# A change to a kernel

A Trainium2 kernel in raw Bass. Each change is traced through the code before it is run; then its result is given, and at the end why.

## The inputs

From the reference program:

~~~python
kernel_name = 'mk_flamingo_gated_d2_seqx_r4_af06a6'
~~~

The reference program's inputs, by name, type and shape:

~~~text
x: float32 [2, 1024, 256]
ctx_2048: float32 [2, 77, 512]
mask_BxS2_if0: int32 [2, 77]
g_xattn: float32 [2]
g_ffn: float32 [2]
L0_xattn_W_in: float32 [256, 256]
L0_xattn_b_in: float32 [256]
L0_xattn_g_res: float32 [256]
L0_xattn_g_init: float32 [512]
L0_ffn_Wr: float32 [256, 8]
L0_ffn_br: float32 [8]
L0_ffn_W1: float32 [8, 256, 1024]
L0_ffn_b1: float32 [8, 1024]
L0_ffn_W2: float32 [8, 1024, 256]
L0_ffn_b2: float32 [8, 256]
L1_xattn_w_qkv: float32 [768, 256]
L1_xattn_w_proj: float32 [256, 256]
L1_xattn_b_proj: float32 [256]
L1_ffn_gate_w: float32 [32, 256]
L1_ffn_w1: float32 [32, 256, 192]
L1_ffn_w3: float32 [32, 256, 192]
L1_ffn_w2: float32 [32, 192, 256]
L1_ffn_e_bias: float32 [32]
~~~

## The kernel

This version passes the check below. Parts that the changes do not touch are left out, as marked.

~~~python
from contextlib import ExitStack, contextmanager
import numpy as np
import concourse.bass as bass
from concourse import mybir
F32 = mybir.dt.float32
BF16 = mybir.dt.bfloat16
F16 = mybir.dt.float16
U32 = mybir.dt.uint32
I32 = mybir.dt.int32
ALU = mybir.AluOpType
ACT = mybir.ActivationFunctionType
AX = mybir.AxisListType
P = 128
B, S, D = 2, 1024, 256
DK = D // P
NTOK = B * S
NTILE = NTOK // P
# ... lines 18 to 20 left out
E0, K0, H0 = 8, 2, 1024
HK0 = H0 // P
E1, K1, I1 = 32, 4, 192
NT0 = (NTOK * K0 - E0) // P + E0
NT1 = (NTOK * K1 - E1) // P + E1
RING0, RING1 = 4, 4
# ... lines 27 to 59 left out
class Chain:
    def __init__(self, eng, sem, carrier=None):
        self.eng, self.sem, self.base, self.k, self.it, self.per, self.carrier = eng, sem, 0, 0, None, 0, carrier
    def __call__(self, ins):
        self.k += 1
        ins.then_inc(self.sem, 1)
        at = self.base + self.k
        self.eng.wait_ge(self.sem, at if self.it is None else self.it * self.per + at)
        if self.carrier is not None:
            self.eng.sem_inc(self.carrier, 1)
    @contextmanager
    def turns(self, it, per, times):
        self.base, self.k, self.it, self.per = self.base + self.k, 0, it, per
        yield
        assert self.k == per, (self.k, per)
        self.base, self.k, self.it = self.base + per * times, 0, None
# ... lines 76 to 94 left out
def make_env(nc, ctx, a, out):
# ... lines 96 to 99 left out
    e.used = []
    def new_semaphore(name):
        e.used.append(nc.alloc_semaphore(name=name))
        return e.used[-1]
    e.sem = new_semaphore
    e.w0_in, e.w2_in = (ctx.enter_context(nc.semaphore(n)) for n in ("w0_in", "w2_in"))
    e.x = sb("x_resident", [P, NTILE, D])
    e.arena = sb("arena", [P, ARENA // 4])
    e.scr = sb("scratch", [P, NTILE * D])
    e.ident = sb("ident", [P, P])
    e.identb = sb("identb", [P, P], BF16)
    e.not_earlier = sb("not_earlier", [P, P], BF16)
    e.onesb = sb("onesb", [P, P], BF16)
    e.iota = sb("iota", [P, P])
    e.iota_p = sb("iota_p", [P, 1])
    e.stats = sb("stats", [P, NTILE, 6])
    e.mean = sb("mean", [P, NTILE])
    e.rstd = sb("rstd", [P, NTILE])
    e.shift = sb("shift", [P, NTILE])
    e.var = sb("var", [P, NTILE])
    e.ve = sb("ve", [P, NTILE])
    e.std = sb("std", [P, NTILE])
    e.tmp = sb("ln_tmp", [P, 4, NTILE])
    e.tg = sb("tanh_gates", [P, 4])
    e.ebias = sb("ebias", [P, E1])
    e.expert = sb("expert", [1, P], I32)
    e.token_u = sb("token_u", [P, NT1 + RING1], U32)
    e.row_u = sb("row_u", [P, NT0], U32)
    e.slot_u = sb("slot_u", [P, NTILE, K1], U32)
    e.gate = sb("gate", [P, NTILE, K1])
    e.xg = sb("xg", [P, RING1, D])
    e.ysb = sb("ysb", [P, RING1, D])
    e.tcol = sb("tcol", [P, RING1], U32)
    e.rcol = sb("rcol", [P, RING1], U32)
    e.bin = sb("b_in", [P, D])
    e.small = sb("small", [P, P])
    e.ps = ctx.enter_context(nc.psum_tensor("ps", [P, 8, HB], F32))
    def dram(name, shape, dt=F32):
        return nc.dram_tensor(name, shape, dt, kind="Internal").ap()
    e.xn = [dram("xn0", [NTOK, D]), dram("xn1", [NTOK, D])]
    e.y = [dram("y0", [NTOK * K0 + P, D]), dram("y1", [NT1 * P, D])]
    e.qp = dram("q_parts", [3, D, NTOK], BF16)
    e.kp = dram("k_parts", [3, D, B, KEYS], BF16)
    def carve(off, shape, dt=F32, base=e.arena):
        n = int(np.prod(shape))
        words = n * (2 if dt in (BF16, F16) else 4) // 4
        v = base[:].rearrange("p a b -> p (a b)") if len(base.shape) == 3 else base[:]
        v = v[:, off // 4: off // 4 + words]
        if dt != F32:
            v = v.bitcast(dt)
        if len(shape) == 2:
            v = v.rearrange("p (a b) -> p a b", b=shape[1])
        if len(shape) == 3:
            v = v.rearrange("p (a b c) -> p a b c", b=shape[1], c=shape[2])
        if len(shape) == 4:
            v = v.rearrange("p (a b c d) -> p a b c d", b=shape[1], c=shape[2], d=shape[3])
        return v
    e.carve = carve
    e.w1 = carve(W1_0, [2, DK, H0])
    e.w2 = carve(W2_0, [E0, HK0, D])
    e.w2b = carve(W2_1, [E1, 2, D])
    e.w13 = carve(W13_1, [RING1, DK, 2 * I1])
    e.raw = Memory()
    e.raw.wqkv = carve(RAW0, [6, D])
    e.raw.wproj = carve(RAW0 + 6 * D * 4, [DK, D])
    e.raw.gate = carve(RAW0 + (6 + DK) * D * 4, [D])
    e.raw.b1 = carve(RAW0 + (7 + DK) * D * 4, [P])
    o = e.b2_at = ARENA0_END
    e.b2bc = carve(o, [E0, D]); o += E0 * D * 4
    e.wqkv_at = o
    e.wqkvT = carve(o, [DK, 3 * D]); o += DK * 3 * D * 4
    e.ctx = carve(o, [B, CD])[0:CL]; o += B * CD * 4
    e.b1T = carve(o, [E0 * HK0]); o += E0 * HK0 * 4
    e.wr = carve(o, [DK, E0]); o += DK * E0 * 4
    e.br = carve(o, [E0]); o += E0 * 4
    e.free0 = o
    e.dep = carve(o, [B, D]); o += B * D * 4
    e.plug = carve(o, [NTOK], BF16); o += NTOK * 2
# ... lines 178 to 184 left out
def prepare(e):
    nc, a, ps = e.nc, e.a, e.ps
    sem = e.sem
# ... lines 188 to 192 left out
    pool_step, dve_step = sem("prep_pool_step"), sem("prep_dve_step")
# ... lines 194 to 197 left out
    def buf(shape, dt=F32):
        size = int(np.prod(shape)) * (2 if dt == BF16 else 4)
        for part in room:
            if part[1] + size <= part[2]:
                part[1] += size
                return e.carve(part[1] - size, shape, dt, base=part[0])
        raise ValueError("no room for " + str(shape))
# ... lines 205 to 217 left out
    begun = e.ysb[:].rearrange("p a b -> p (a b)").bitcast(BF16).rearrange("p (b t) -> p b t", b=B)[0:CL]
# ... lines 219 to 222 left out
    same = ps[0:CL, TRB, 0:BC].rearrange("p (b q) -> p b q", b=B)
    turn = []
# ... lines 225 to 231 left out
    with nc.Block() as block:
# ... lines 233 to 252 left out
        def _(pool):
            ch = Chain(pool, pool_step)
# ... lines 255 to 258 left out
            g.affine_select(out=tri, in_=tri, compare_op=ALU.is_ge, fill=0.0, base=0, pattern=[[1, CL]], channel_multiplier=-1)
            g.affine_select(out=earlier, in_=earlier, compare_op=ALU.is_gt, fill=0.0, base=0, pattern=[[-1, CL]], channel_multiplier=1)
            g.iota(iota_t, pattern=[[1, S]], base=0, channel_multiplier=0, allow_small_or_imprecise_dtypes=True)
# ... lines 262 to 264 left out
            g.affine_select(out=e.ident[:], in_=e.ident[:], compare_op=ALU.not_equal, fill=1.0, base=0, pattern=[[-1, P]], channel_multiplier=1).then_inc(ident_set, 1)
            for k, w in enumerate(decay):
                ch(g.affine_select(out=tdec, in_=tdec, compare_op=ALU.not_equal, fill=w, base=-k, pattern=[[1, CL]], channel_multiplier=-1))
            pool.sem_inc(decay_set, 1)
# ... lines 269 to 272 left out
            g.affine_select(out=e.identb[:], in_=e.identb[:], compare_op=ALU.not_equal, fill=1.0, base=0, pattern=[[-1, P]], channel_multiplier=1)
            g.affine_select(out=e.not_earlier[:], in_=e.not_earlier[:], compare_op=ALU.is_gt, fill=-1.0, base=0, pattern=[[1, P]], channel_multiplier=-1)
            g.iota(e.iota[:], pattern=[[1, P]], base=0, channel_multiplier=0, allow_small_or_imprecise_dtypes=True)
            g.iota(e.iota_p[:], pattern=[[0, 1]], base=0, channel_multiplier=1, allow_small_or_imprecise_dtypes=True)
# ... lines 277 to 318 left out
        def _(dve):
# ... lines 320 to 336 left out
            for b in range(B):
                v.scalar_tensor_tensor(same[:, b, :], bidx[:, b * CL:(b + 1) * CL], bidx[:, BC + b:BC + b + 1], earlier, ALU.is_equal, ALU.mult)
            ch(v.tensor_scalar(inside, bidx[:, BC:BC + B], 0.0, None, ALU.is_ge))
            ch(v.tensor_reduce(copies, same, AX.X, ALU.add))
            ch(v.scalar_tensor_tensor(counts, copies, 0.0, inside, ALU.is_equal, ALU.mult))
# ... lines 342 to 388 left out
    turn, raw = [], e.raw
# ... lines 390 to 410 left out
def mix_and_score(e):
    nc, ps, sem = e.nc, e.ps, e.sem
# ... lines 413 to 418 left out
    U, R = 4, 8
# ... lines 420 to 423 left out
    xn = e.carve(0, [U, D], base=e.scr)
    xT = e.carve(U * D * 4, [2, DK, P], base=e.scr)
    oh = e.carve(U * D * 4 + 2 * D * 4, [U, P], base=e.scr)
    zT = e.carve(U * D * 4 + 2 * D * 4 + U * P * 4, [2, DK, P], base=e.scr)
    zn = e.carve(ZN_AT, [R, D])
    e.logits = e.carve(LOGITS_AT, [NTILE, E0], base=e.scr)
    STEPS_ALL = NTILE + BEHIND + LAG
    with nc.Block() as block:
# ... lines 432 to 442 left out
        def _(dve):
# ... lines 444 to 448 left out
            def patch(i):
                v.tensor_scalar(oh[0:CL, i % U, :], e.plug[0:CL, i * P:(i + 1) * P], e.iota_p[0:CL, :], None, ALU.is_equal).then_inc(oh_ready, 1)
# ... lines 451 to 547 left out
def route(e, layer):
    nc, ps, sem = e.nc, e.ps, e.sem
    ne, kk, nt = ((E0, K0, NT0), (E1, K1, NT1))[layer]
    nm = f"ro{layer}_"
    step, act_in, act_out, pool_step = (sem(nm + n) for n in ("step", "act_in", "act_out", "pool_step"))
    mask_ready, rank_raw, first_ready, first_raw, parts_ready = (sem(nm + n) for n in ("mask", "rank_raw", "first", "first_raw", "parts"))
    off_ready, row_ready, col_ready, pick_used, token_raw = (sem(nm + n) for n in ("off_ready", "row_ready", "col_ready", "pick_used", "token_raw"))
    tr_raw = sem(nm + "tr_raw")
    TRB = 4
    ring = RING1 * D * 4
    free = [[e.scr, 0, LOGITS_AT], [e.scr, LOGITS_AT + NTILE * ne * 4, NTILE * D * 4], [e.xg, 0, ring], [e.ysb, 0, ring]]
    def buf(shape, dt=F32):
        size = int(np.prod(shape)) * (2 if dt in (BF16, F16) else 4)
        for part in free:
            if part[1] + size <= part[2]:
                part[1] += size
                return e.carve(part[1] - size, shape, dt, base=part[0])
        raise ValueError("no room for " + str(shape))
    def flat(ap):
        return ap.rearrange("p a b -> p (a b)")
    N, NQ = NTILE * ne, NTILE * kk
    W, WA = 4, (1, 2)
    TURNS = NQ // W
    place = buf([NTILE, ne]); work = buf([NTILE, ne])
    upto_i = buf([ne, NTILE]); carry = buf([ne, NTILE])
    assert layer == 0 or free[0][1] >= E1_SCRATCH
    chosen = buf([kk, NTILE, ne], BF16)
    sel, sig = (e.logits, None) if layer == 0 else (place, e.logits)
    e.chosen, e.sig = chosen, sig
    maskb = buf([NTILE, ne], BF16)
    top = buf([NTILE, 8]); topi = buf([NTILE, 8]).bitcast(U32); topf = top
    tiles_i = buf([ne]).bitcast(I32); tiles = buf([ne]); upto = buf([ne]); start = buf([ne]); below = buf([ne])
    first = buf([1])
    slot = buf([NTILE, kk]); slot_i = buf([NTILE, kk]).bitcast(I32)
    part_i = buf([NTILE, kk]).bitcast(I32); part = buf([NTILE, kk]); minus_part = buf([NTILE, kk])
    tile_i = part_i; tile_f = buf([NTILE, kk])
    row1 = buf([NTILE, kk]); minus_row1 = buf([NTILE, kk])
    choice_rows = NTOK if layer == 0 else 0
    spare = buf([1])
    w = buf([NTILE, kk]); tot = buf([NTILE])
    row_i = buf([nt]).bitcast(I32); none = buf([nt]) if layer == 0 else None
    if layer == 0:
        row_is, col_is, off = ([buf([W, n]) for _ in range(2)] for n in (P, nt, P))
    else:
        row_is = [flat(place).bitcast(F16)[:, n * W * P:(n + 1) * W * P].rearrange("p (w c) -> p w c", c=P) for n in range(2)]
        col_is = [flat(upto_i).bitcast(F16)[:, n * W * nt:(n + 1) * W * nt].rearrange("p (w c) -> p w c", c=nt) for n in range(2)]
        off = [flat(work)[:, n * 2 * P:(n + 1) * 2 * P].rearrange("p (w c) -> p w c", c=P) for n in range(2)]
    def rows_before(t):
        return t // 2 * sum(WA) + t % 2 * WA[0]
    def bc(ap, n):
        return ap.unsqueeze(2).broadcast_to([P, ap.shape[1], n])
    with nc.Block() as block:
        @block.gpsimd
        def _(pool):
            g_ = nc.gpsimd
            g_.iota(row1, pattern=[[P, NTILE], [choice_rows, kk]], base=1, channel_multiplier=1, allow_small_or_imprecise_dtypes=True)
            g_.iota(minus_row1, pattern=[[-P, NTILE], [-choice_rows, kk]], base=-1, channel_multiplier=-1, allow_small_or_imprecise_dtypes=True)
            g_.iota(spare, pattern=[[0, 1]], base=NTOK * kk + 1, channel_multiplier=1, allow_small_or_imprecise_dtypes=True).then_inc(pool_step, 1)
        if layer == 0:
            @block.sync
            def _(sp):
                for ex in range(W2_EARLY, E0):
                    load_w2_first(e, sp, ex)
                load_b2(e, sp)
        @block.scalar
        def _(act):
            act.wait_ge(act_in, 1)
            if layer == 0:
                nc.scalar.activation(w, w, ACT.Exp).then_inc(act_out, 1)
            else:
                nc.scalar.activation(sig, e.logits, ACT.Exp, scale=-1.0).then_inc(act_out, 1)
            if layer == 0:
                act.wait_ge(tr_raw, 1)
                nc.scalar.activation(e.b1T, ps[:, TRB, 0:E0 * HK0], ACT.Copy)
            act.wait_ge(parts_ready, 1)
            mf = minus_part.rearrange("p i k -> p (i k)")
            act.wait_ge(pool_step, 1)
            rf, mrf = flat(row1), flat(minus_row1)
            for t in range(TURNS):
                for u in range(WA[t % 2]):
                    if t >= 2:
                        act.wait_ge(row_ready, rows_before(t - 2) + u + 1)
                    q = t * W + u
                    nc.scalar.activation(off[t % 2][:, u, :], e.iota[:], ACT.Abs, bias=mf[:, q:q + 1]).then_inc(off_ready, 1)
                for u in range(WA[t % 2]):
                    act.wait_ge(off_ready, rows_before(t) + u + 1)
                    if t >= 2:
                        act.wait_ge(pick_used, (t - 2) * W + u + 1)
                    q = t * W + u
                    nc.scalar.activation(row_is[t % 2][:, u, :], off[t % 2][:, u, :], ACT.Relu, bias=rf[:, q:q + 1], scale=mrf[:, q:q + 1]).then_inc(row_ready, 1)
        @block.vector
        def _(dve):
# ... lines 640 to 653 left out
            if layer == 0:
                ch(v.tensor_tensor(w, top[:, :, 0:kk], bc(top[:, :, 0], kk), ALU.subtract))
                v.engine_nop().then_inc(act_in, 1)
            ch(v.tensor_copy(topf, topi))
            for k in range(kk):
                v.tensor_tensor(chosen[:, k], e.iota[:, 0:ne].unsqueeze(1).broadcast_to([P, NTILE, ne]), bc(topf[:, :, k], ne), ALU.is_equal)
            ch(v.memset(tot, 0.0))
            for k in range(1, kk - 1):
                ch(v.tensor_tensor(maskb, maskb if k > 1 else chosen[:, 0], chosen[:, k], ALU.add))
            v.tensor_tensor(maskb, maskb if kk > 2 else chosen[:, 0], chosen[:, kk - 1], ALU.add).then_inc(mask_ready, 1)
            if layer == 0:
# ... lines 665 to 667 left out
                ch(v.scalar_tensor_tensor(e.gate[:, :, 0:kk], w, e.tg[:, 2:3], bc(tot, kk), ALU.mult, ALU.mult))
# ... lines 669 to 674 left out
            ch(v.tensor_scalar(tiles_i, tiles_i, 7, None, ALU.logical_shift_right))
            v.memset(below, 1.0)
            ch(v.tensor_copy(tiles, tiles_i))
            ch(v.tensor_tensor_scan(upto, below, tiles, 0.0, ALU.mult, ALU.add))
            ch(v.tensor_tensor(start, upto, tiles, ALU.subtract))
            ch(v.tensor_tensor(place, ps[:, 0, 0:N].rearrange("p (i e) -> p i e", e=ne), upto_i.rearrange("p e i -> p i e"), ALU.add))
            ch(v.scalar_tensor_tensor(place, start.unsqueeze(1).broadcast_to([P, NTILE, ne]), float(P), place, ALU.mult, ALU.add))
            for k in range(kk):
                ch(v.tensor_tensor(work, chosen[:, k], place, ALU.mult))
                ch(v.tensor_reduce(slot[:, :, k], work, AX.X, ALU.add))
            ch(v.tensor_copy(slot_i, slot))
            if layer == 1:
                v.tensor_copy(e.slot_u[:], slot)
            ch(v.tensor_scalar(part_i, slot_i, P - 1, None, ALU.bitwise_and))
            v.tensor_copy(part, part_i)
            ch(v.tensor_scalar(minus_part, part_i, -1.0, None, ALU.mult))
            v.engine_nop().then_inc(parts_ready, 1)
            ch(v.tensor_scalar(tile_i, slot_i, 7, None, ALU.logical_shift_right))
            ch(v.tensor_copy(tile_f, tile_i))
            dve.wait_ge(pool_step, 1)
            pf, tf, rf = (z.rearrange("p i k -> p (i k)") for z in (part, tile_f, row1))
            for t in range(TURNS):
                q = t * W
                if t >= 2:
                    dve.wait_ge(pick_used, q - W)
                v.tensor_tensor(col_is[t % 2], e.iota[:, 0:nt].unsqueeze(1).broadcast_to([P, W, nt]), bc(tf[:, q:q + W], nt), ALU.is_equal).then_inc(col_ready, 1)
                for u in range(WA[t % 2], W):
                    v.tensor_scalar(row_is[t % 2][:, u, :], e.iota[:], pf[:, q + u:q + u + 1], rf[:, q + u:q + u + 1], ALU.is_equal, ALU.mult).then_inc(col_ready, 1)
            ch(v.tensor_scalar(below, upto, e.iota_p[:], None, ALU.is_le))
            ch(v.tensor_reduce(first, below, AX.X, ALU.add))
            v.tensor_scalar(first, first, float(ne - 1), None, ALU.min).then_inc(first_ready, 1)
            dve.wait_ge(token_raw, 1)
            row = ps[:, 3, 0:nt]
            if layer == 0:
                v.tensor_scalar(none, row, 0.0, spare, ALU.is_equal, ALU.mult)
            ch(v.tensor_scalar(row_i, row, -1.0, None, ALU.add))
            if layer == 0:
                v.scalar_tensor_tensor(e.row_u[:], none, -1.0, row, ALU.add, ALU.add)
            v.tensor_scalar(e.token_u[:, 0:nt].bitcast(I32), row_i, NTOK - 1, None, ALU.bitwise_and)
            dve.wait_ge(first_raw, 1)
            v.tensor_copy(e.expert[0:1, :], ps[0:1, 2, 0:P])
        @block.tensor
        def _(pe):
            if layer == 0:
                nc.tensor.transpose(ps[:, TRB, 0:E0 * HK0], e.raw.b1[0:E0 * HK0, :], e.ident[0:E0 * HK0, 0:E0 * HK0]).then_inc(tr_raw, 1)
            pe.wait_ge(mask_ready, 1)
            m = maskb.rearrange("p i e -> p (i e)")
            nc.tensor.matmul(ps[:, 0, 0:N], e.not_earlier[:], m, start=True, stop=True).then_inc(rank_raw, 1)
            nc.tensor.matmul(ps[:, 1, 0:N], e.onesb[:], m, start=True, stop=True).then_inc(rank_raw, 1)
            for t in range(TURNS):
                for u in range(W):
                    made = t * W - rows_before(t) + t
                    if u < WA[t % 2]:
                        pe.wait_ge(row_ready, rows_before(t) + u + 1)
                        pe.wait_ge(col_ready, made + 1)
                    else:
                        pe.wait_ge(col_ready, made + 1 + u - WA[t % 2] + 1)
                    end = t == TURNS - 1 and u == W - 1
                    ins = nc.tensor.matmul(ps[:, 3, 0:nt], row_is[t % 2][:, u, :], col_is[t % 2][:, u, :], start=t == 0 and u == 0, stop=end)
                    ins.then_inc(token_raw if end else pick_used, 1)
            pe.wait_ge(first_ready, 1)
            nc.tensor.transpose(ps[0:1, 2, 0:P], first, e.ident[:]).then_inc(first_raw, 1)
def move_tiles0(e, pool, gathered, tcol_ready, y_ready, y_stored):
    nt, ring = NT0, RING0
    carrier = e.sem("ga0_carrier")
    LAG = 2 + ring
    def gather(j, r):
        pool.wait_ge(tcol_ready, j + 1)
        pool.sem_inc(carrier, 1)
        pool.indirect_dma_start(out=e.xg[:, r, :], out_offset=None, in_=e.xn[0],
                                in_offset=bass.IndirectOffsetOnAxis(ap=e.tcol[:, r:r + 1], axis=0)).then_inc(gathered[r], 16)
    def scatter(j, r):
        if isinstance(j, int) and j < 0:
# ... lines 748 to 758 stand in the diff
        scatter(j - LAG, (j - LAG) % ring)
    turns = (nt - head) // ring
    with pool.Fori(0, turns) as t:
        for u in range(ring):
            gather(t * ring + (head + u), u)
            scatter(t * ring + (head + u - LAG), (u - LAG) % ring)
    for j in range(head + turns * ring, nt + LAG):
        if j < nt:
            gather(j, j % ring)
        scatter(j - LAG, (j - LAG) % ring)
def gather_tiles1(e, block, gathered, tcol_ready):
    nt, ring = NT1, RING1
    carrier = e.sem("ga1_carrier")
    @block.gpsimd
    def _(pool):
        def gather(j, r):
            pool.wait_ge(tcol_ready, j + 1)
            pool.sem_inc(carrier, 1)
            pool.indirect_dma_start(out=e.xg[:, r, :], out_offset=None, in_=e.xn[1],
                                    in_offset=bass.IndirectOffsetOnAxis(ap=e.tcol[:, r:r + 1], axis=0)).then_inc(gathered[r], 16)
        for j in range(ring):
            gather(j, j)
        turns = (nt - ring) // ring
        with pool.Fori(0, turns) as t:
            for u in range(ring):
                gather(t * ring + (ring + u), u)
        for j in range(ring + turns * ring, nt):
            gather(j, j % ring)
def token_column(e, dve, j, r, ready):
    e.nc.vector.tensor_copy(e.tcol[:, r:r + 1], e.token_u[:, bass.ds(j, 1)]).then_inc(ready, 1)
def experts0_to_attention(e):
    nc, ps, sem = e.nc, e.ps, e.sem
    gathered = [sem(f"e0_gathered{r}") for r in range(RING0)]
# ... lines 792 to 798 stand in the diff
    w1 = e.w1
    HALF = HK0 // 2
    XB, HB0, YB = 0, 1, 5
    def at_least(j, n):
        return not isinstance(j, int) or j >= n
    def chunk(r, k):
        return ps[:, HB0 + r % 2 * 2 + k // HALF, (k % HALF) * P:(k % HALF + 1) * P]
    project = combine_and_project(e, y_ready, y_stored)
    attention = attend(e, project)
    with nc.Block() as block:
        @block.gpsimd
        def _(pool):
            move_tiles0(e, pool, gathered, tcol_ready, y_ready, y_stored)
            project.gpsimd(pool)
            attention.gpsimd(pool)
        @block.sync
        def _(sp):
            def body(j, r, turn, first, last):
                ex = sp.value_load(e.expert[0:1, bass.ds(j, 1)], min_val=0, max_val=E0 - 1)
                if at_least(j, 2):
                    sp.wait_ge(h_raw, j * 2 - 2)
                sp.dma_start(w1[:, r % 2], e.a["L0_ffn_W1"][bass.ds(ex, 1)].rearrange("e (k p) h -> p (e k) h", p=P)).then_inc(w1_in[r % 2], 16)
            tile_loop(sp, NT0, RING0, body)
            project.sync(sp)
            attention.sync(sp)
        @block.tensor
        def _(pe):
            pe.wait_ge(e.w0_in, 16 * (E0 + 1))
            def expert(j):
                return pe.value_load(e.expert[0:1, bass.ds(j, 1)], min_val=0, max_val=E0 - 1)
            def turn_x(j, r, turn):
                pe.wait_ge(gathered[r], turn * 16 + 16)
# ... lines 831 to 833 left out
            def up(j, r, turn):
                pe.wait_ge(w1_in[r % 2], turn * (RING0 // 2 * 16) + (r // 2 + 1) * 16)
# ... lines 836 to 852 left out
            def body(j, r, turn, first, last):
                up(j, r, turn)
                if not last:
                    turn_x(j + 1, (r + 1) % RING0, turn + (r + 1) // RING0)
                if not first:
                    down(j - 1, (r - 1) % RING0)
            turn_x(0, 0, 0)
            tile_loop(pe, NT0, RING0, body)
            down(NT0 - 1, (NT0 - 1) % RING0)
            project.tensor(pe)
            attention.tensor(pe)
        @block.scalar
        def _(act):
            def copy_x(j, r):
                act.wait_ge(x_turned, j + 1)
                nc.scalar.activation(xT[:, r % 2].rearrange("p k t -> p (k t)"), ps[:, XB, 0:D], ACT.Copy).then_inc(xT_ready, 1)
            def body(j, r, turn, first, last):
                if not last:
                    copy_x(j + 1, (r + 1) % RING0)
                ex = act.value_load(e.expert[0:1, bass.ds(j, 1)], min_val=0, max_val=E0 - 1)
                act.wait_ge(h_raw, j * 2 + 1)
                if at_least(j, 2):
                    act.wait_ge(y_raw, j - 1)
                for k in range(HALF):
                    nc.scalar.activation(hT[:, r % 2, k, :], chunk(r, k), ACT.Relu, bias=e.b1T[:, bass.ds(ex * HK0 + k, 1)]).then_inc(low_ready, 1)
            copy_x(0, 0)
            tile_loop(act, NT0, RING0, body)
            project.scalar(act)
            attention.scalar(act)
        @block.vector
        def _(dve):
            v = nc.vector
# ... lines 885 to 891 stand in the diff
            def next_column(j, r):
                if not isinstance(j, int) or j + RING0 < NT0:
                    dve.wait_ge(x_turned, j + 1)
                    token_column(e, dve, j + RING0, r, tcol_ready)
            def body(j, r, turn, first, last):
                ex = dve.value_load(e.expert[0:1, bass.ds(j, 1)], min_val=0, max_val=E0 - 1)
                dve.wait_ge(h_raw, j * 2 + 2)
                if at_least(j, 2):
                    dve.wait_ge(y_raw, j - 1)
                for k in range(HALF, HK0):
                    v.tensor_scalar(hT[:, r % 2, k, :], chunk(r, k), e.b1T[:, bass.ds(ex * HK0 + k, 1)], 0.0, ALU.add, ALU.max).then_inc(high_ready, 1)
                if not last:
                    next_column(j + 1, (r + 1) % RING0)
                if not first:
                    out(j - 1, (r - 1) % RING0, turn if r else turn - 1, isinstance(j, int) and j <= RING0)
            for j in range(RING0):
                token_column(e, dve, j, j, tcol_ready)
            next_column(0, 0)
            tile_loop(dve, NT0, RING0, body)
            out(NT0 - 1, (NT0 - 1) % RING0, (NT0 - 1) // RING0, False)
            project.vector(dve)
            attention.vector(dve)
def experts1(e):
    nc, ps, sem = e.nc, e.ps, e.sem
    gathered = [sem(f"e1_gathered{r}") for r in range(RING1)]
    w13_in = [sem(f"e1_w13_in{r}") for r in range(RING1)]
    x_turned, xT_ready = sem("e1_x_turned"), sem("e1_xT_ready")
    gu_raw, silu_ready, h_ready = sem("e1_gu_raw"), sem("e1_silu_ready"), sem("e1_h_ready")
    y_raw, y_ready, tcol_ready = sem("e1_y_raw"), sem("e1_y_ready"), sem("e1_tcol_ready")
    y_stored = [sem(f"e1_y_stored{r}") for r in range(RING1)]
    o = 0
    xT = e.carve(o, [2, DK, P], base=e.scr); o += 2 * DK * P * 4
    silu = e.carve(o, [2, 2, P], base=e.scr); o += 2 * 2 * P * 4
    hT = e.carve(o, [2, 2, P], base=e.scr); o += 2 * 2 * P * 4
# ... lines 926 to 930 left out
    def at_least(j, n):
        return not isinstance(j, int) or j >= n
    def before(j, n):
        return not isinstance(j, int) or j < n
    with nc.Block() as block:
        gather_tiles1(e, block, gathered, tcol_ready)
        @block.sync
        def _(sp):
# ... lines 939 to 944 left out
            def store(j, r):
                sp.wait_ge(y_ready, j + 1)
                sp.dma_start(e.y[1][bass.ds(j * P, P), :], e.ysb[:, r, :]).then_inc(y_stored[r], 16)
# ... lines 948 to 953 left out
            turns = (NT1 - LAG_Y) // RING1
# ... lines 955 to 957 left out
            for j in range(LAG_Y + turns * RING1, NT1):
                body(j, j % RING1, None, False, False)
            for j in range(NT1 - LAG_Y, NT1):
                store(j, j % RING1)
            for r in range(RING1):
                sp.wait_ge(y_stored[r], 16 * ((NT1 - 1 - r) // RING1 + 1))
        @block.tensor
        def _(pe):
# ... lines 966 to 986 left out
            def body(j, r, turn, first, last):
# ... lines 988 to 990 left out
                if isinstance(j, int) and j == 2:
# ... lines 992 to 994 left out
                if before(j, NT1 - 2):
# ... lines 996 to 998 left out
            tile_loop(pe, NT1, RING1, body)
            for j in (NT1 - 2, NT1 - 1):
                down(j, j % RING1)
        @block.scalar
        def _(act):
# ... lines 1004 to 1008 left out
            def body(j, r, turn, first, last):
# ... lines 1010 to 1015 left out
                if before(j, NT1 - 2):
# ... lines 1017 to 1019 left out
            tile_loop(act, NT1, RING1, body)
        @block.vector
        def _(dve):
            v = nc.vector
            def out(j, r, turn):
                if at_least(j, RING1):
                    dve.wait_ge(y_stored[r], turn * 16)
                dve.wait_ge(y_raw, j + 1)
                v.tensor_copy(e.ysb[:, r, :], ps[:, YB + r % 2, 0:D]).then_inc(y_ready, 1)
            def next_column(j, r):
                if not isinstance(j, int) or j + RING1 < NT1:
# ... lines 1031 to 1047 left out
            tile_loop(dve, NT1, RING1, body)
            for j in (NT1 - 2, NT1 - 1):
                out(j, j % RING1, j // RING1)
def combine1(e):
    nc, sem = e.nc, e.sem
    kk = K1
    got = [sem(f"co1_got{i}") for i in range(NTILE)]
    step, added, stored, weight_step = sem("co1_step"), sem("co1_added"), sem("co1_stored"), sem("co1_weight_step")
    yg = e.carve(0, [NTILE, kk, D])
    o = NTILE * kk * D * 4
    scores = e.carve(o, [kk, NTILE * E1]); o += kk * NTILE * E1 * 4
    w = e.carve(o, [NTILE, kk]); o += NTILE * kk * 4
    tot = e.carve(o, [NTILE])
    with nc.Block() as block:
        @block.gpsimd
        def _(pool):
            for i in range(NTILE):
                for k in range(kk):
                    pool.indirect_dma_start(out=yg[:, i, k, :], out_offset=None, in_=e.y[1],
                                            in_offset=bass.IndirectOffsetOnAxis(ap=e.slot_u[:, i, k:k + 1], axis=0)).then_inc(got[i], 16)
        @block.vector
        def _(dve):
            v = nc.vector
            ch = Chain(dve, weight_step)
            for k in range(kk):
                ins = v.tensor_tensor(scores[:, k].rearrange("p (i e) -> p i e", e=E1), e.chosen[:, k], e.sig, ALU.mult)
            ch(ins)
            for k in range(kk):
# ... lines 1076 to 1079 left out
            ch(v.scalar_tensor_tensor(e.gate[:], w, e.tg[:, 3:4], tot.unsqueeze(2).broadcast_to([P, NTILE, kk]), ALU.mult, ALU.mult))
            for i in range(NTILE):
                for k in range(kk):
                    if k == 0:
                        dve.wait_ge(got[i], 16 * kk)
                    else:
                        dve.wait_ge(step, i * (kk - 1) + k)
                    v.scalar_tensor_tensor(e.x[:, i, :], yg[:, i, k, :], e.gate[:, i, k:k + 1], e.x[:, i, :],
                                           ALU.mult, ALU.add).then_inc(step if k < kk - 1 else added, 1)
# ... lines 1089 to 1095 left out
def attention_buffers(e):
    def place(start, end):
        at = [start]
        def buf(shape, dt=F32):
            got = e.carve(at[0], shape, dt)
            at[0] += int(np.prod(shape)) * (2 if dt in (BF16, F16) else 4)
            assert at[0] <= end, (at[0], end)
            return got
# ... lines 1104 to 1110 left out
    buf = place(v_at, e.b2_at)
    e.xn_a = buf([4, D]); e.xT_a = buf([2, DK, HB]); e.parts = [buf([4, 3, HB], BF16), e.carve(0, [4, 3, HB], BF16, base=e.scr)]; e.left = buf([4, HB])
    buf = place(v_at, e.b2_at)
# ... lines 1114 to 1118 left out
    buf = place(e.wqkv_at, k_at)
    e.prob = [buf([GH, HB]), prob1]
    e.mx = buf([2 * GH, TPB // 2, 3]).rearrange("p (c h) t k -> p c h t k", c=2); e.row_max = buf([GH, TPB // 2]); e.neg_all = buf([P], BF16); e.rest = buf([GH, TPB // 2]); e.negT = buf([P], BF16)
    e.neg = e.neg_all[:, 0:3 * GH * TPB // 2].rearrange("p (n h t) -> p n h t", n=3, h=GH)
    e.rec = buf([TPB // 2, GH])
    e.sums = buf([TPB // 2, GH, HD + 1])
    e.att = e.carve(0, [NTILE, D], base=e.scr)
def combine_and_project(e, y_ready, y_stored):
    nc, ps, sem, a = e.nc, e.ps, e.sem, e.a
    step, var_ready, std_ready, shift_ready = (sem("qkv_" + n) for n in ("step", "var", "std", "shift"))
    xn_ready, xT_raw, xT_ready, v_raw, v_done = (sem("qkv_" + n) for n in ("xn_ready", "xT_raw", "xT_ready", "v_raw", "v_done"))
    unit_raw, part0, left1, part1, unit_done = (sem("qkv_" + n) for n in ("unit_raw", "part0", "left1", "part1", "unit_done"))
    stored = e.qkv_stored = [[sem(f"qkv_stored{n}_{u}") for u in range(4)] for n in range(2)]
    e.loaded = [sem(f"at_loaded{u}") for u in range(2)]
    e.q2_loaded = [sem(f"at_q2_loaded{u}") for u in range(2)]
    e.unit_done = unit_done
    U = 4
    CH = NTOK // HB
    kp = e.kp.rearrange("c (k p) b t -> k p b c t", p=P)
    SCALE = (float(HD) ** -0.5, 1.0)
    XB, VB, UB = 0, 2, 4
    kk = K0
    got = [sem(f"qkv_got{i}") for i in range(NTILE)]
    summed, added = sem("qkv_summed"), sem("qkv_added")
    yg = e.carve(YG0, [NTILE, kk, D])
    wturn = later_turns(e)
    w_raw, w_done = sem("qkv_w_raw"), sem("qkv_w_done")
    NTR = 4
    def gpsimd(pool):
        def third_parts(c, w):
            for n in range(4):
                pool.wait_ge(part1, (c + 1) * 4 + n + 1)
                nc.gpsimd.tensor_tensor(e.parts[c % 2][:, n, 2, 0:w], e.left[:, n, 0:w], e.parts[c % 2][:, n, 1, 0:w], ALU.subtract).then_inc(unit_done, 1)
        third_parts(-1, CL)
# ... lines 1153 to 1159 stand in the diff
        for n in range(4):
            sp.wait_ge(unit_done, n + 1)
            sp.dma_start(kp[n % DK, :, n // DK, :, 0:CL], e.parts[1][:, n, :, 0:CL]).then_inc(stored[1][n], 16)
        for c in range(CH - 1):
            store_chunk(e, sp, c)
            if (c + 1) * HB == S:
                for n in range(4):
                    sp.wait_ge(stored[0][n], 16 * (c // 2 + 1))
                    sp.wait_ge(stored[1][n], 16 * (1 + (c + 1) // 2))
                load_group(e, sp, 0, 0)
    def tensor(pe):
        for n, (src, rows, dst) in enumerate(wturn):
            if n >= NTR:
                pe.wait_ge(w_done, n - NTR + 1)
            nc.tensor.transpose(ps[:, XB + n % NTR, 0:rows], src, e.ident[0:rows, 0:rows]).then_inc(w_raw, 1)
        pe.wait_ge(w_done, len(wturn))
        pe.wait_ge(y_ready, NT0)
        for n in range(4):
            nc.tensor.transpose(ps[:, UB + n, 0:CL], e.ctx[:, n // DK, (n % DK) * P:(n % DK + 1) * P], e.ident[0:CL, 0:CL]).then_inc(unit_raw, 1)
        def turn(c):
            for u in range(U):
                i = c * U + u
                pe.wait_ge(xn_ready, i + 1)
                if i >= 2:
                    pe.wait_ge(xT_ready, i - 1)
                for k in range(DK):
                    last = nc.tensor.transpose(ps[:, XB + i % 2, k * P:(k + 1) * P], e.xn_a[:, u, k * P:(k + 1) * P], e.ident[:])
                last.then_inc(xT_raw, 1)
        turn(0)
        for c in range(CH):
            for u in range(U):
# ... lines 1191 to 1344 left out
def attend(e, project):
    nc, ps, sem = e.nc, e.ps, e.sem
# ... lines 1347 to 1351 left out
    step, carrier = sem("at_step"), sem("at_carrier")
# ... lines 1353 to 1359 left out
    def misc_before(g):
        if isinstance(g, int) and g == 0:
            return PROLOGUE
        return g * PER_GROUP + (HT + HT // 2)
    def maxima_before(g):
        if isinstance(g, int) and g == 0:
# ... lines 1366 to 1393 left out
    class Odds:
        def __init__(self):
            self.base, self.n = 0, 0
        def at(self, base):
            self.base, self.n = base, 0
        def next(self):
            self.n += 1
            return self.base + (self.n - 1)
    def projections_stored(eng):
        for n in range(2):
            for unit in range(4):
                eng.wait_ge(e.qkv_stored[n][unit], 16 * (NTOK // HB // 2 + n))
    def sync(sp):
# ... lines 1407 to 1411 left out
        store_chunk(e, sp, NTOK // HB - 1)
# ... lines 1413 to 1425 left out
    def gpsimd(pool):
        g_ = nc.gpsimd
        ch = Chain(pool, step, carrier)
        pool.wait_ge(project.v_done, NTILE)
        pool.wait_ge(e.unit_done, 4 * (NTOK // HB + 1))
        for u in range(2):
            ch(g_.memset(e.v_g[u][:, :, :, HD:HD + 1], 1.0))
        ch(g_.memset(e.neg_all, 0.0))
        def values(g, u):
            b, gg = batch_of(g)
            cols = e.v_all[:, b, :, bass.ds(gg * (GH * HD), GH * HD)]
            g_.tensor_copy(e.v_g[u][0:CL, 0, :, 0:HD], cols[0:CL, 0, :].rearrange("p (h r) -> p h r", h=GH)).then_inc(v_ready, 1)
            for mt in range(1, MT):
                pool.wait_ge(v_ready, g * MT + mt)
                pool.sem_inc(carrier, 1)
                g_.tensor_copy(e.v_g[u][:, mt, :, 0:HD], cols[:, mt, :].rearrange("p (h r) -> p h r", h=GH)).then_inc(v_ready, 1)
        def negate(g, c):
            pool.wait_ge(rows_max, g * 2 + (1 + c))
            pool.sem_inc(carrier, 1)
            ch(g_.tensor_scalar(e.rest, e.row_max, -1.0, None, ALU.mult))
            ch(g_.tensor_scalar(e.neg[:, 0], e.rest, 1.0, None, ALU.mult))
            ch(g_.tensor_tensor(e.rest, e.rest, e.neg[:, 0], ALU.subtract))
            ch(g_.tensor_scalar(e.neg[:, 1], e.rest, 1.0, None, ALU.mult))
            g_.tensor_tensor(e.neg[:, 2], e.rest, e.neg[:, 1], ALU.subtract).then_inc(neg_ready, 1)
        def normalise(b, gg, c, count):
            pool.wait_ge(half_inverted, count)
            pool.sem_inc(carrier, 1)
            for t in range(HT):
                ins = g_.tensor_tensor(e.att[:, b * TPB + (c * HT + t), bass.ds(gg * (GH * HD), GH * HD)].rearrange("p (h r) -> p h r", h=GH),
# ... lines 1455 to 1461 left out
        for u in range(2):
            g_.memset(e.k_aug[u][QROWS:AROWS, :, :], 1.0).then_inc(ones_set, 1)
            pool.wait_ge(ones_set, u + 1)
        negate(0, 0)
        for i in range(NTILE):
            last = g_.tensor_tensor(e.x[:, i, :], e.x[:, i, :], e.bproj, ALU.add)
        last.then_inc(bias_added, 1)
        pool.wait_ge(bias_added, 1)
        g_.memset(e.w2b[IB:IB_PAD, :, 1, :], 0.0).then_inc(pad_set, 1)
        pool.wait_ge(pad_set, 1)
        def body(g, u, first, last):
            if not last:
                if not first:
                    pool.wait_ge(pv_done, g * STEPS)
                    pool.sem_inc(carrier, 1)
# ... lines 1477 to 1485 left out
    def tensor(pe):
        odds = Odds()
        def odd():
            n = odds.next()
            if not (isinstance(n, int) and n == 0):
                pe.wait_ge(misc_done, n)
        def maximum(g, u, c, n, pos, before):
# ... lines 1493 to 1496 left out
            elif pos == 0 and not (isinstance(before, int) and before == 0):
# ... lines 1498 to 1516 left out
        def weigh(g, u, s):
# ... lines 1518 to 1520 left out
            if mt == 0 and not (isinstance(g, int) and g == 0 and s == 0):
# ... lines 1522 to 1526 left out
        def score(g, u, s, h):
# ... lines 1528 to 1530 left out
            if not (isinstance(g, int) and g == 0 and n < NSB):
# ... lines 1532 to 1536 left out
        pe.wait_ge(project.left1, 4 * (NTOK // HB + 1))
# ... lines 1538 to 1592 left out
    def scalar(act):
# ... lines 1594 to 1597 left out
        def turned(count):
            act.wait_ge(misc_raw, odds.next() + 1)
            if not (isinstance(count, int) and count == 1):
# ... lines 1601 to 1603 left out
        def body(g, u, first, last):
            odds.at(misc_before(g))
            for s in range(STEPS):
                rows = key_rows(s % MT)[1]
                for h in range(GH):
                    act.wait_ge(s_raw, g * (GH * STEPS) + (s * GH + h + 1))
                    if h == 0 and not (isinstance(g, int) and g == 0 and s < 2):
# ... lines 1611 to 1627 left out
    def vector(dve):
        v = nc.vector
        odds = Odds()
        dve.wait_ge(project.left1, 4 * (NTOK // HB + 1))
# ... lines 1632 to 1640 left out
        def row_max(g, c):
            dve.wait_ge(max_done, g * (2 * MAXES) + (c + 1) * MAXES)
            dve.wait_ge(misc_done, odds.base + odds.n)
            if not (isinstance(g, int) and g == 0 and c == 0):
                dve.wait_ge(neg_ready, g * 2 + c)
            v.tensor_reduce(e.row_max, e.mx[:, c], AX.X, ALU.max).then_inc(rows_max, 1)
        def invert(count, use):
            dve.wait_ge(misc_done, use + 1)
            if not (isinstance(count, int) and count == 1):
                dve.wait_ge(half_done, count - 1)
            v.reciprocal(e.rec, e.sums[:, :, :, HD]).then_inc(half_inverted, 1)
        def turned(g, c):
            dve.wait_ge(misc_raw, odds.next() + 1)
            if not (isinstance(g, int) and g == 0 and c == 0):
# ... lines 1655 to 1701 left out
def project_and_score(e):
    nc, ps, sem = e.nc, e.ps, e.sem
# ... lines 1704 to 1710 left out
    aT = e.ysb[:].rearrange("p u (k t) -> p u k t", k=DK)
# ... lines 1712 to 1777 left out
                    if j >= 2:
                        act.wait_ge(lg_raw, j - 1)
                    nc.scalar.activation(zT[:, j % 2, :, :].rearrange("p k t -> p (k t)"), ps[:, ZB + j % 2, 0:D], ACT.Copy).then_inc(zT_ready, 1)
        @block.vector
        def _(dve):
            v = nc.vector
            ch = Chain(dve, step)
            for s in range(LAG, STEPS_ALL):
                i = s - LAG
                if i < NTILE:
                    dve.wait_ge(o_raw, i + 1)
                    v.scalar_tensor_tensor(e.x[:, i, :], ps[:, OB + i % 2, 0:D], e.tg[:, 1:2], e.x[:, i, :], ALU.mult, ALU.add).then_inc(x_new, 1)
                if 1 <= i <= NTILE:
                    dve.wait_ge(x_new, i)
                    ins = v.bn_stats(e.stats[:, i - 1, :], e.x[:, i - 1, :])
                if s >= STATS_AT and (s - STATS_AT) % CHUNK == 0 and s - STATS_AT < NTILE:
                    ch(ins)
                    chunk_moments(ch, v, e, (s - STATS_AT) // CHUNK).then_inc(var_ready, 1)
                if s > STATS_AT and (s - STATS_AT - 1) % CHUNK == 0 and s - STATS_AT - 1 < NTILE:
                    c = (s - STATS_AT - 1) // CHUNK
                    dve.wait_ge(std_ready, c + 1)
                    chunk_shift(ch, v, e, c).then_inc(shift_ready, 1)
                j = s - BEHIND - LAG
                if j >= 0:
                    dve.wait_ge(lg_raw, j + 1)
                    v.tensor_copy(e.logits[:, j, :], ps[:, LB + j % 2, 0:E1]).then_inc(lg_done, 1)
def flamingo_block(nc, out, **inputs):
    with ExitStack() as ctx:
        e = make_env(nc, ctx, inputs, out)
        attention_buffers(e)
        for stage, *args in ((prepare,), (mix_and_score,), (route, 0)):
            stage(e, *args)
# ... lines 1810 to 1816 stand in the diff
         "L1_xattn_b_proj", "L1_ffn_gate_w", "L1_ffn_w1", "L1_ffn_w3", "L1_ffn_w2", "L1_ffn_e_bias")
def kernel(**inputs):
    import concourse.bacc as bacc
    from concourse.bass_utils import run_bass_kernel_spmd
    nc = bacc.Bacc("TRN2", target_bir_lowering=False, num_devices=1)
    arrays = {"in_" + n: np.ascontiguousarray(inputs[n]) for n in NAMES}
    aps = {n: nc.dram_tensor("in_" + n, arrays["in_" + n].shape, mybir.dt.from_np(arrays["in_" + n].dtype), kind="ExternalInput").ap() for n in NAMES}
    out = nc.dram_tensor("out", (B, S, D), F32, kind="ExternalOutput").ap()
    flamingo_block(nc, out, **aps)
    return run_bass_kernel_spmd(nc, [arrays], core_ids=[0]).results[0]["out"]
~~~

## The check

Each version is built for the chip and then run in the instruction-level simulator with its race detector on. The run must end, and the outputs must be finite and agree with the reference within bounds. A version can fail by a data race, a semaphore race, a deadlock, NaN or inf, wrong values, a read of memory that it has not written, or a refusal by the build. The simulator fills memory that was never written with NaN and refuses most reads of bytes that still belong to an earlier tile.

## Change 1, to the kernel above

~~~diff
--- before.py
+++ after.py
@@ -748,11 +748,8 @@
             return
         pool.wait_ge(y_ready, j + 1)
         pool.sem_inc(carrier, 1)
-        if not (isinstance(j, int) and j == 0):
-            pool.wait_ge(y_stored, j * 16)
-            pool.sem_inc(carrier, 1)
         pool.indirect_dma_start(out=e.y[0], out_offset=bass.IndirectOffsetOnAxis(ap=e.rcol[:, r:r + 1], axis=0),
-                                in_=e.ysb[:, r, :], in_offset=None).then_inc(y_stored, 16)
+                                in_=e.ysb[:, r, :], in_offset=None).then_inc(y_stored[r], 16)
     head = LAG + 1 + ring - (LAG + 1) % ring
     for j in range(head):
         gather(j, j % ring)
@@ -792,7 +789,7 @@
     x_turned, xT_ready = sem("e0_x_turned"), sem("e0_xT_ready")
     h_raw, low_ready, high_ready = sem("e0_h_raw"), sem("e0_low_ready"), sem("e0_high_ready")
     y_raw, y_ready, tcol_ready = sem("e0_y_raw"), sem("e0_y_ready"), sem("e0_tcol_ready")
-    y_stored = sem("e0_y_stored")
+    y_stored = [sem(f"e0_y_stored{r}") for r in range(RING0)]
     w1_in = [sem(f"e0_w1_in{n}") for n in range(2)]
     xT = e.carve(0, [2, DK, P], base=e.scr)
     hT = e.carve(2 * DK * P * 4, [2, HK0, P], base=e.scr)
@@ -885,7 +882,7 @@
             def out(j, r, turn, fresh):
                 ex = dve.value_load(e.expert[0:1, bass.ds(j, 1)], min_val=0, max_val=E0 - 1)
                 if not fresh:
-                    dve.wait_ge(y_stored, j * 16 - (RING0 - 1) * 16)
+                    dve.wait_ge(y_stored[r], turn * 16)
                 v.tensor_copy(e.rcol[:, r:r + 1], e.row_u[:, bass.ds(j, 1)])
                 dve.wait_ge(y_raw, j + 1)
                 v.tensor_tensor(e.ysb[:, r, :], ps[:, YB + r % 2, 0:D], e.b2bc[:, ex, :], ALU.add).then_inc(y_ready, 1)
@@ -1153,7 +1150,8 @@
         for c in range(CH):
             third_parts(c, HB)
     def sync(sp):
-        sp.wait_ge(y_stored, 16 * NT0)
+        for r in range(RING0):
+            sp.wait_ge(y_stored[r], 16 * ((NT0 - 1 - r) // RING0 + 1))
         y = e.y[0][0:NTOK * kk, :].rearrange("(k i p) d -> p i k d", k=kk, p=P)
         for i in range(NTILE):
             sp.dma_start(yg[:, i, :, :], y[:, i, :, :]).then_inc(got[i], 16)
@@ -1810,7 +1808,11 @@
         nc.clear_and_free_semaphores(e.used)
         nc.all_engine_barrier()
         e.used = []
-        for stage, *args in ((experts0_to_attention,), (project_and_score,), (route, 1), (experts1,), (combine1,)):
+        experts0_to_attention(e)
+        nc.clear_and_free_semaphores(e.used)
+        nc.all_engine_barrier()
+        e.used = []
+        for stage, *args in ((project_and_score,), (route, 1), (experts1,), (combine1,)):
             stage(e, *args)
 NAMES = ("x", "ctx_2048", "mask_BxS2_if0", "g_xattn", "g_ffn", "L0_xattn_W_in", "L0_xattn_b_in", "L0_xattn_g_res", "L0_xattn_g_init",
          "L0_ffn_Wr", "L0_ffn_br", "L0_ffn_W1", "L0_ffn_b1", "L0_ffn_W2", "L0_ffn_b2", "L1_xattn_w_qkv", "L1_xattn_w_proj",
~~~

### Trace

1. The diff, hunk by hunk.
 - Hunk 1: `scatter` in `move_tiles0` loses `pool.wait_ge(y_stored, j * 16)` and its `sem_inc(carrier, 1)`. The indirect DMA into `e.y[0]` now increments `y_stored[r]`.
 - Hunk 2: `y_stored` becomes a list of four semaphores.
 - Hunk 3: `out` on the Vector engine waits for `y_stored[r] >= turn * 16`; this guards `e.rcol[:, r]` and `e.ysb[:, r]`.
 - Hunk 4: the sync queue waits for four totals before it reads `e.y[0]`.
 - Hunk 5: after `experts0_to_attention` the used semaphores are cleared and freed, followed by an all-engine barrier and `e.used = []`.

2. Constants. `NTOK` is 2048, so `NT0 = (4096 - 8) // 128 + 8 = 31 + 8 = 39`. In `move_tiles0`, `LAG = 6`, `head = 7 + 4 - 3 = 8` and `turns = 31 // 4 = 7`. The prologue j = 0..7 scatters -6..1, and the negatives return. The loop scatters `t * 4 + 2 + u`, so 2..29. The tail j = 36..44 scatters 30..38. That is 39 scatters in total.

3. Does the slot passed to `scatter` match its tile? In the loop at t = 0, u = 0, tile 2 has slot (0 - 6) % 4 = 2. At u = 3, tile 5 has slot (-3) % 4 = 1. In the tail at j = 44, tile 38 has slot 2. All equal tile mod 4, so each increment lands on the semaphore of its own slot.

4. Does the wait in `out` ask for the right count? The call is `out(j - 1, (r - 1) % RING0, turn if r else turn - 1, isinstance(j, int) and j <= RING0)`.
 - At j = 1..4, tiles 0..3 are fresh and skip the wait, which is right because no earlier tile used those slots.
 - At j = 5, r = 1, turn = 1: tile 4, slot 0, wait 16. Tile 0 is the only earlier store there.
 - At j = 20, r = 0, turn = 5: tile 19, slot 3, turn 4, wait 64. Tiles 3, 7, 11 and 15 give exactly 64.
 - The last call is `out(38, 2, 9, False)`, wait 144. Tiles 2, 6, ..., 34 are nine stores, giving 144.
 The body of `tile_loop` is left out, but `pe.wait_ge(gathered[r], turn * 16 + 16)` uses `turn` with the same meaning.

5. Can partial increments of two DMAs meet one of these waits? The Trainium skill's DMA page warns that two DMAs in flight on one semaphore can satisfy a multiple of 16 together. Here tile j + 4 cannot be scattered until `pool.wait_ge(y_ready, j + 1)` sees its own `y_ready`. The `tensor_tensor` that posts it comes after the Vector wait on tile j's full 16. One scatter per slot is therefore in flight at a time, and no semaphore race appears here.

6. Are `rcol` and `ysb` safe? The Vector wait precedes `v.tensor_copy(e.rcol[:, r:r + 1], ...)` and the write of `e.ysb[:, r, :]`, and the previous reader of both slots is the scatter whose completion was counted. The scatter itself waits for `y_ready`, posted by the sum. The column copy sits in front of it on the same engine, as before; this change does not alter that pair. The SBUF side holds.

7. Does the sync queue wait for everything? `16 * ((38 - r) // 4 + 1)` gives 160, 160, 160 and 144 for r = 0..3. That is 10 + 10 + 10 + 9 = 39 stores, so the later loads of `yg` follow every scatter.

8. What did the removed wait do beyond the slots? It held scatter j until `y_stored >= j * 16`, that is, until all j earlier scatters had landed. All scatters were thus in a chain over the destination `e.y[0]`. Which order remains? Tile j is before tile j + 4 through the Vector engine (step 5). For tiles j and j + 1, the pool waits only for `y_ready` and then issues. `y_ready` of j + 1 depends on `y_raw` and on slot (j + 1) % 4, neither of which involves completion of scatter j. Up to four scatters can be in flight. Being on one pool queue does not help: the Trainium skill's DMA page states that DMAs through the same engine are not ordered and that only the completion semaphore orders them.

9. Do those scatters touch the same DRAM rows? Real choices have distinct rows. Empty slots do not. `spare` is an iota with base `NTOK * kk + 1` and multiplier 1, so partition p holds 4097 + p. `none` is that value where `row` is 0, and `row_u = none - 1 + row` gives 4096 + p. The row depends on the partition alone and not on the tile; `e.y[0]` has `NTOK * K0 + P` rows, so there are only 128 spare rows for all 39 tiles. Within one DMA the indices are unique; between DMAs they repeat.

10. Do two tiles within distance three have empty slots at one partition? There are 39 * 128 = 4992 slots and 4096 choices, so 896 are empty. Tiles in use number the sum of the eight rounded-up counts. If each expert's last tile is about half full, that is near 36, leaving tiles 36, 37 and 38 wholly empty. Each then writes all of rows 4096..4223. Scatters 36, 37 and 38 use slots 0, 1 and 2 and nothing orders them. One wholly empty tile 38 would also meet the partly filled tile 37 at partition 127. Even with all 39 in use, the empties average 112 per expert, so neighbouring short experts would meet. If the detector takes the whole of `e.y[0]` as the indirect output, every neighbouring pair conflicts.

11. Would the values suffer? The read is `e.y[0][0:NTOK * kk, :]`, which leaves the spare rows out, so the result stays right. The fault is an unordered write against a write, which the race detector judges without regard to use.

12. The new clear. Completion of the scatters and of the `kp` stores is awaited inside the stage, by the sync waits and by `projections_stored`. The end of `attend` and most of `project_and_score` are left out, so whether a later stage uses a freed semaphore cannot be read here. The shown calls create their own names, and `w0_in` and `w2_in` do not come from `e.sem`. Three additional semaphores are small beside what is freed.

13. Weighing. Ring counts, slots and totals all agree. What is lost is the order between scatters of neighbouring tiles, which write shared spare rows in `e.y[0]`. This is met during the first expert layer and does not depend on timing if the detector follows ordering edges. The forecast is a data race in DRAM; the remaining doubt is whether the detector counts writes of one pool queue as unordered.

Verdict before the run: it fails with a data race (chance of passing: 20 in 100).

### Result

The version failed with a data race.

~~~text
RaceCondition: Single-core race (core 0)
WRITE(y0) without proper synchronization with prior op WRITE(y0) that updates e0_y_stored2 to 128, but this WRITE only waited on e0_y_stored2 >= 112 since its last clear or decrement (28 increments before that are not counted). Both are SDMA packets (numbered per (queue, engine) ring, over the whole run, in the order their producers registered them): prior is packet #67 on SWDGE queue 0 (qPoolDynamic) engine 8; current is packet #69 on SWDGE queue 0 (qPoolDynamic) engine 8: same ring (engine 8), but no packet from #67 up to (not including) #69 carries DMB or WB, and a bit on the later packet i [cut]
Prior Instruction I-1468 :  PL DMACopy out=[dt.float32@y0_set:[[256, 4224], [1, 256]]] in=[dt.float32@ysb_set+512:[[1024, 128], [1, 256]], dt.uint32@rcol_set+2:[[4, 128], [1, 1]], R[Pool_last_index_1466]] queue=qPoolDynamic mode=Copy oob_is_err=True cce_op=AluOpType.bypass single_packet=False ant_dge_precooked=False  update:S[e0_y_stored2]+=16
Current Instruction I-1478 :  PL DMACopy out=[dt.float32@y0_set:[[256, 4224], [1, 256]]] in=[dt.float32@ysb_set+768:[[1024, 128], [1, 256]], dt.uint32@rcol_set+3:[[4, 128], [1, 1]], R[Pool_last_index_1476]] queue=qPoolDynamic mode=Copy oob_is_err=True cce_op=AluOpType.bypass single_packet=False ant_dge_precooked=False  update:S[e0_y_stored3]+=16
~~~

## Why change 1 failed

Another version passed the same check. Against the failing version:

~~~diff
--- before.py
+++ after.py
@@ -137,7 +137,7 @@
     def dram(name, shape, dt=F32):
         return nc.dram_tensor(name, shape, dt, kind="Internal").ap()
     e.xn = [dram("xn0", [NTOK, D]), dram("xn1", [NTOK, D])]
-    e.y = [dram("y0", [NTOK * K0 + P, D]), dram("y1", [NT1 * P, D])]
+    e.y = [dram("y0", [NTOK * K0 + RING0 * P, D]), dram("y1", [NT1 * P, D])]
     e.qp = dram("q_parts", [3, D, NTOK], BF16)
     e.kp = dram("k_parts", [3, D, B, KEYS], BF16)
     def carve(off, shape, dt=F32, base=e.arena):
@@ -583,7 +583,7 @@
     tile_i = part_i; tile_f = buf([NTILE, kk])
     row1 = buf([NTILE, kk]); minus_row1 = buf([NTILE, kk])
     choice_rows = NTOK if layer == 0 else 0
-    spare = buf([1])
+    spare = buf([NT0 + 1])
     w = buf([NTILE, kk]); tot = buf([NTILE])
     row_i = buf([nt]).bitcast(I32); none = buf([nt]) if layer == 0 else None
     if layer == 0:
@@ -602,7 +602,7 @@
             g_ = nc.gpsimd
             g_.iota(row1, pattern=[[P, NTILE], [choice_rows, kk]], base=1, channel_multiplier=1, allow_small_or_imprecise_dtypes=True)
             g_.iota(minus_row1, pattern=[[-P, NTILE], [-choice_rows, kk]], base=-1, channel_multiplier=-1, allow_small_or_imprecise_dtypes=True)
-            g_.iota(spare, pattern=[[0, 1]], base=NTOK * kk + 1, channel_multiplier=1, allow_small_or_imprecise_dtypes=True).then_inc(pool_step, 1)
+            g_.iota(spare, pattern=[[0, (NT0 + 1) // RING0], [P, RING0]], base=NTOK * kk + 1, channel_multiplier=1, allow_small_or_imprecise_dtypes=True).then_inc(pool_step, 1)
         if layer == 0:
             @block.sync
             def _(sp):
@@ -706,7 +706,7 @@
             dve.wait_ge(token_raw, 1)
             row = ps[:, 3, 0:nt]
             if layer == 0:
-                v.tensor_scalar(none, row, 0.0, spare, ALU.is_equal, ALU.mult)
+                v.scalar_tensor_tensor(none, row, 0.0, spare[:, 0:nt], ALU.is_equal, ALU.mult)
             ch(v.tensor_scalar(row_i, row, -1.0, None, ALU.add))
             if layer == 0:
                 v.scalar_tensor_tensor(e.row_u[:], none, -1.0, row, ALU.add, ALU.add)
~~~

The rule is that the detector wants an ordering edge between two DMA writes to the same bytes, even on one pool queue. The message says so: "same ring", and no packet between them "carries DMB or WB". The Trainium skill's DMA page agrees that only the completion semaphore orders them.

The change removed `pool.wait_ge(y_stored, j * 16)`, which held each scatter until all earlier ones had landed. That wait protected the passing kernel. What remains is the Vector wait of slot r, which orders tile j only before tile j + 4 and the tiles after it.

The prior write takes `e0_y_stored2` to 128, the eighth store of slot 2: tile 30. The current write uses slot 3, likely tile 31. It inherits only the 112 (seven stores, through tile 26).

The shared bytes are spare rows: the other version changes only where these lie, and it passes. `spare` gives row 4096 + p for any tile. Tiles 0..30 hold 3968 slots, fewer than 4096 choices, so tile 31 is in use; both tiles would then be partly filled and meet at partition 127. The message prints the whole of `y0` as output, so the exact rows are inferred.

The repair gives tile t rows 4096 + 128 * (t % 4) + p, so tiles sharing rows are four apart and ordered. That is a cure.

On a chip, not run, the output should survive: `e.y[0][0:NTOK * kk, :]` never reads spare rows.

The trace in hindsight. The forecast was right. Steps 8 and 9 decided it: the lost chain between neighbouring scatters, and spare rows that depend on the partition alone. Step 10's "near 36" tiles in use was a guess about the input; the pair reported, likely tiles 30 and 31, comes before its example of 36, 37 and 38, and fits its other case of neighbouring short experts. The result settles the doubt in step 13: one pool queue does not count as order. The pass of the other version, whose scatters are still unchained, speaks against a detector that takes the whole table as output, which step 10 left open. Step 12 rested on left-out lines; this failure does not test it, but the other version keeps the new clear and passed.

To carry over. When one chained semaphore for indirect stores is split per ring slot, check which destination rows different slots can share, padding rows included, since the per-slot waits leave the stores of tiles less than a ring apart unordered.
